# A change to a kernel

A Trainium2 kernel in raw Bass. Each change is traced through the code before it is run; then its result is given, and at the end why.

## The inputs

From the reference program:

~~~python
kernel_name = 'mk_gnn_resnorm_d1_gnn_r8_cb563f'
_drawn_inputs = setup_inputs
def setup_inputs(seed: int=0):
    np.random.seed(seed)
    _w = jnp.asarray
    def _rec_inputs():
        import jax
        import jax.numpy as jnp
        _gk = jax.random.key(seed)
        x = -0.0008691 + 1 * jax.random.normal(jax.random.fold_in(_gk, 1), (12500, 128), jnp.float32)
        _s = jax.random.randint(jax.random.fold_in(_gk, 2), (100000,), 0, 12500, jnp.int32)
        _d = jax.random.randint(jax.random.fold_in(_gk, 3), (100000,), 0, 12500, jnp.int32)
        _loop = jnp.arange(12500, dtype=jnp.int32)
        src = jnp.concatenate([_s, _d, _loop])
        dst = jnp.concatenate([_d, _s, _loop])
        _o = jnp.argsort(dst, stable=True)
        src = src[_o]
        dst = dst[_o]
        return (x, src, dst)
    x, src, dst = _rec_inputs()
    def _L0_gnn_setup():
        import jax, jax.numpy as jnp
        import numpy as np
        N_NODES = 1250
        N_EDGES = 80000
        D_IN = 128
        D_OUT = 128
        key = jax.random.key(seed)
        ks = jax.random.split(key, 8)
        x = jax.random.normal(ks[0], (N_NODES, D_IN), dtype=jnp.float32)
        edge_index = jax.random.randint(ks[1], (2, N_EDGES), 0, N_NODES, dtype=jnp.int64)
        batch = jnp.zeros((N_NODES,), dtype=jnp.int64)
        s_in = 1.0 / np.sqrt(D_IN)
        s_out = 1.0 / np.sqrt(D_OUT)
        W_lin = jax.random.uniform(ks[2], (D_OUT, D_IN), jnp.float32, -s_in, s_in)
        b_lin = jax.random.uniform(ks[3], (D_OUT,), jnp.float32, -s_in, s_in)
        W_gate = jax.random.uniform(ks[4], (1, D_IN), jnp.float32, -s_in, s_in)
        b_gate = jax.random.uniform(ks[5], (1,), jnp.float32, -s_in, s_in)
        W_out = jax.random.uniform(ks[6], (D_OUT, D_OUT), jnp.float32, -s_out, s_out)
        b_out = jax.random.uniform(ks[7], (D_OUT,), jnp.float32, -s_out, s_out)
        return {'x': x, 'edge_index': edge_index, 'batch': batch, 'W_lin': W_lin, 'b_lin': b_lin, 'W_gate': W_gate, 'b_gate': b_gate, 'W_out': W_out, 'b_out': b_out}
    _L0_gnn_all = _L0_gnn_setup()
    _L0_gnn_in = {k: v for k, v in _L0_gnn_all.items() if k in ('W_lin', 'b_lin', 'W_gate', 'b_gate', 'W_out', 'b_out')}
    del _L0_gnn_all
    return {'x': x, 'src': src, 'dst': dst, 'L0_gnn_W_lin': _L0_gnn_in['W_lin'], 'L0_gnn_b_lin': _L0_gnn_in['b_lin'], 'L0_gnn_W_gate': _L0_gnn_in['W_gate'], 'L0_gnn_b_gate': _L0_gnn_in['b_gate'], 'L0_gnn_W_out': _L0_gnn_in['W_out'], 'L0_gnn_b_out': _L0_gnn_in['b_out']}
def setup_inputs(seed=0):
    import zlib
    import numpy as np
    out = dict(_drawn_inputs(seed))
    spreads = {}
    factors = {}
    for name, (base, spread) in spreads.items():
        noise = np.random.default_rng([zlib.crc32(name.encode()), seed]).standard_normal(out[name].shape)
        drawn = base * np.exp(spread * noise) if base else spread * noise
        out[name] = jnp.asarray(drawn.astype(out[name].dtype))
    for name, factor in factors.items():
        out[name] = (out[name] * factor).astype(out[name].dtype)
    return out
~~~

## The kernel

This version passes the check below. Parts that the changes do not touch are left out, as marked.

~~~python
import numpy as np
import concourse.bass as bass
from concourse import mybir
from contextlib import ExitStack
F32 = mybir.dt.float32
BF16 = mybir.dt.bfloat16
I32 = mybir.dt.int32
ALU = mybir.AluOpType
ACT = mybir.ActivationFunctionType
AX = mybir.AxisListType
ENGINE = mybir.EngineType
P = 128
NODES, FEAT, EDGES = 12500, 128, 212500
BLOCKS = -(-NODES // P)
# ... lines 15 to 19 left out
LOG_COLS, LOG_ROWS = 7, 7
LOG_BIG = LOG_COLS + LOG_ROWS
LOG_KEYS = LOG_BIG + 3
BCOLS = 1 << LOG_COLS
# ... lines 24 to 40 left out
SET_CHUNKS = tuple(-(-n // T) for n in SET_TILES)
FIRST_CHUNK = (0, SET_CHUNKS[0])
CHUNKS = sum(SET_CHUNKS)
SET_SLOTS = tuple(n + BLOCKS - 1 for n in SET_TILES)
SET_ROUNDS = tuple(-(-n // T) for n in SET_SLOTS)
FIRST_ROUND = (0, SET_ROUNDS[0])
ROUNDS = sum(SET_ROUNDS)
RING = 5
WINDOW = 4
BATCH = 4
NB = T // BATCH
PLACES_AT = 5
WIDTH = FEAT + 1
# ... lines 54 to 60 stand in the diff
SPILLS = ((0, 40), (40, 80), (80, BLOCKS))
TURN = 3
X_PARTS = 10
BIAS_PARTS = 3
BATCHES = [(at, min(TURN, NODE_COLS - at)) for at in range(0, NODE_COLS, TURN)]
NEG = -1.0e30
FAR = 1.0e6
TINY = 1e-16
GB = 7
# ... lines 70 to 75 stand in the diff
    for h in range(SETS):
        assert KEY_COLS[h] <= COLS[h] and SET_TILES[h] * P >= P * MAIN_COLS[h] + REST_ROWS[h] and SET_TILES[h] < BIG[h] * BCOLS
        assert batches_upto(FIRST_ROUND[h] + SET_ROUNDS[h]) * BATCH - batches_upto(FIRST_ROUND[h]) * BATCH - SET_SLOTS[h] < 2
    assert SET_SLOTS[0] % BATCH == 0 and FIRST_CHUNK[1] * T * P <= KEYS[0] and TAIL_ROWS * P > SET_CHUNKS[1] * T * P - KEYS[1] + 1
    for n, (lo, hi) in enumerate(SPILLS):
        assert (SET_CHUNKS[0] + 1 + n) * T - SET_TILES[0] >= hi or hi == BLOCKS
        assert n == 0 or lo >= n * T
    assert FINAL[0][1] % GB == 0 and FINAL[0][1] <= (SET_ROUNDS[1] - 1) * T - SET_TILES[1] - 1
    assert BLOCKS % GB == 0 and GROUPS % 2 == 0 and all(batches_of(r) % 2 == 0 for r in range(ROUNDS))
# ... lines 85 to 87 left out
def chunk_of(r):
    h, n = set_of_round(r)
    return FIRST_CHUNK[h] + n if n < SET_CHUNKS[h] else None
def set_of_chunk(c):
# ... lines 92 to 104 stand in the diff
    h, n = set_of_chunk(c)
    return min(T, SET_TILES[h] - n * T)
def batches_of(r):
    h, n = set_of_round(r)
    return -(-min(T, SET_SLOTS[h] - n * T) // BATCH)
def batches_upto(r):
    return sum(batches_of(q) for q in range(r))
def slots_upto(r):
    return batches_upto(r) * BATCH
# ... lines 114 to 137 left out
def stretches(h):
    def turned(k):
        return kinds(k, ("turned", min(k - LOG_COLS, LOG_ROWS)), ("back", 1))
    here = kinds(LOG_COLS, ("signs", 1), ("rows", LOG_COLS))
    for k in range(LOG_COLS + 1, LOG_KEYS + 1):
        here += kinds(k, ("signs", 1))
        for step in kinds(k, ("big", max(0, k - LOG_BIG))):
            if 1 << k - LOG_BIG - 1 - step[2] >= JOINT[h]:
                yield by_turns(h, here, LAGS[h])
                yield [(h, 0) + step]
                here = []
# ... lines 149 to 153 left out
        here = kinds(k, ("rows", LOG_COLS))
    if h == 1:
        yield by_turns(h, here, LAGS[h])
    else:
        last = turned(LOG_KEYS)
# ... lines 159 to 171 left out
def turnings(steps):
    return [step for step in steps if step[3] in ("forth", "back")]
def as_float(bits):
    return float(np.array([bits], np.uint32).view(np.float32)[0])
def graph_attention(nc, x, src, dst, w_lin, b_lin, w_gate, b_gate, w_out, b_out, out):
    check_shapes()
    with ExitStack() as ctx:
        def sb(name, shape, dt=F32):
            return ctx.enter_context(nc.sbuf_tensor(name, shape, dt))
        def sem(name):
            return ctx.enter_context(nc.semaphore(name))
# ... lines 183 to 191 left out
        sums = nodes_sb[:, 0:BLOCKS * ROW]
# ... lines 193 to 207 left out
        ident = sb("ident", [P, P])
# ... lines 209 to 267 left out
        x_at = {g: group_in(first_keys, g * GB * FEAT) for g in range(3)}
        kept_at, x_load, kept_load = {}, {g: 0 for g in range(3)}, {}
# ... lines 270 to 278 left out
        loads_in = [3] + [len(loads) for loads in tail_loads]
        loads_in[x_load[GROUPS - 1]] += 1
        mixed = [group_in(buf, 0) for buf in late_keys]
        warm = sb("warm", [P, 1])
        kept_den, kept_max = sb("kept_den", [P, BLOCKS]), sb("kept_max", [P, BLOCKS])
        fresh_max, top_max, kept_scale, fresh_scale = (buf[:, GB * FEAT:GB * FEAT + BLOCKS] for buf in late_keys)
        none, inv_den = top_max, fresh_max
        stats = sb("stats", [P, GB, 6])
        mean_var = [sb(f"mean_var{k}", [P, GB, 2]) for k in range(2)]
        std, inv_std, shift = ([sb(f"{name}{k}", [P, GB]) for k in range(2)] for name in ("std", "inv_std", "shift"))
        bank = [ctx.enter_context(nc.psum_tensor(f"bank{k}", [P, 512], F32)) for k in range(8)]
        gate_rows = bank[5][0:T, 0:P]
        tile_pen_ps, tile_max_ps = bank[6][0:1, 384:384 + T], bank[5][0:1, 128:128 + T]
        ended_ps = bank[5][:, 256:256 + T]
        carry_ps = bank[5][0:T, 192:193]
# ... lines 294 to 300 stand in the diff
        x_loaded, weights_loaded = [sem(f"x_loaded{q}") for q in range(X_PARTS)], sem("weights_loaded")
        mixers_loaded, bias_loaded, blank_loaded, blank_row_ready = sem("mixers_loaded"), sem("bias_loaded"), sem("blank_loaded"), sem("blank_row_ready")
        bias_mixed, bias_copied, bias_step, row_bias_ready = sem("bias_mixed"), sem("bias_copied"), sem("bias_step"), sem("row_bias_ready")
        iotas_ready, consts_ready = sem("iotas_ready"), sem("consts_ready")
        nodes_turned, nodes_copied, nodes_mixed, rows_kept, ones_ready = (
            sem("nodes_turned"), sem("nodes_copied"), sem("nodes_mixed"), sem("rows_kept"), sem("ones_ready"))
        table_stored, keys_stored, zero_ready = sem("table_stored"), sem("keys_stored"), sem("zero_ready")
        wo_turned, wo_copied, wc_ready, wc_copied = sem("wo_turned"), sem("wo_copied"), sem("wc_ready"), sem("wc_copied")
        steps_done, turned, turn_copied, part_stored = (
            [[sem(f"{name}{h}{g}") for g in range(2)] for h in range(SETS)] for name in ("steps_done", "turned", "turn_copied", "part_stored"))
        columns_kept, sums_zeroed, ends_kept = sem("columns_kept"), sem("sums_zeroed"), sem("ends_kept")
        sums_kept = [sem(f"sums_kept{n}") for n in range(len(SPILLS))]
        sums_blank = sem("sums_blank")
        ends_ready, ended_summed, slots_placed = sem("ends_ready"), sem("ended_summed"), sem("slots_placed")
        rows_chosen, places_ready, drops_chosen, drops_ready = sem("rows_chosen"), sem("places_ready"), sem("drops_chosen"), sem("drops_ready")
        k3_loaded = sem("k3_loaded")
        k3_used = sem("k3_used")
        prep_done, prep_turned, prep_copied = sem("prep_done"), sem("prep_turned"), sem("prep_copied")
        first_dst_ready, first_dst_turned, first_dst_copied = sem("first_dst_ready"), sem("first_dst_turned"), sem("first_dst_copied")
        rows_gathered = [sem(f"rows_gathered{k}") for k in range(RING)]
        gates_turned, run_max_done, tile_max_turned, carry_done, carry_turned = (
            sem("gates_turned"), sem("run_max_done"), sem("tile_max_turned"), sem("carry_done"), sem("carry_turned"))
# ... lines 323 to 331 stand in the diff
        first_order, late_order = sort_orders()
        def cols_of(h, g):
            return slice(PARTS[h][g][0] * BCOLS, PARTS[h][g][1] * BCOLS)
        def turn_count(k, kind):
            return 2 * (k - LOG_COLS - 1) + (1 if kind == "forth" else 2)
# ... lines 337 to 345 stand in the diff
                return a[bass.ds(g * GB * P, GB * P), :].rearrange("(c p) f -> p c f", p=P)
            if parts == "full":
                return a[g * GB * P:g * GB * P + (GB - 1) * P, :].rearrange("(c p) f -> p c f", p=P)
            return a[NODES - LAST_ROWS:NODES, :]
        @block.sync
        def _(sp):
            def load_edges(into, edges, h, loaded):
                main = slice(EDGE_AT[h], EDGE_AT[h] + P * MAIN_COLS[h])
# ... lines 354 to 369 left out
            def load_x(g, loaded):
                if g == GROUPS - 1:
                    sp.dma_start(x_at[g][:, 0:GB - 1, :], group_of(x, g, "full")).then_inc(loaded, 16)
                    sp.dma_start(x_at[g][0:LAST_ROWS, GB - 1, :], group_of(x, g, "rest")).then_inc(loaded, 16)
                else:
                    sp.dma_start(x_at[g][:, :, :], group_of(x, g, "whole")).then_inc(loaded, 16)
# ... lines 376 to 403 left out
            for n, (lo, hi) in enumerate(SPILLS):
                sp.wait_ge(sums_added, slots_upto(SET_CHUNKS[0] + n + 1) + 2 * BATCH)
                sp.dma_start(kept_sums[:, lo * ROW:hi * ROW], sums[:, lo * ROW:hi * ROW]).then_inc(sums_kept[n], 16)
# ... lines 407 to 410 left out
            for k, loads in enumerate(tail_loads):
                sp.wait_ge(tiles_summed, last_use(CHUNKS - RING + k))
                for what, g in loads:
                    if what == "x":
                        load_x(g, tail_in[k + 1])
                    else:
                        sp.dma_start(kept_at[g], kept_sums[:, g * GB * ROW:(g + 1) * GB * ROW].rearrange("p (c f) -> p c f", f=ROW)).then_inc(tail_in[k + 1], 16)
            for g in range(GROUPS):
                sp.wait_ge(out_ready, g + 1)
                if g == GROUPS - 1:
                    sp.dma_start(group_of(out, g, "full"), x_at[g][:, 0:GB - 1, :]).then_inc(stored, 16)
                    sp.dma_start(group_of(out, g, "rest"), x_at[g][0:LAST_ROWS, GB - 1, :]).then_inc(stored, 16)
                else:
                    sp.dma_start(group_of(out, g, "whole"), x_at[g][:, :, :]).then_inc(stored, 16)
            sp.wait_ge(stored, 16 * (GROUPS + 1))
        @block.gpsimd
        def _(pool):
# ... lines 428 to 435 left out
            pool.tensor_tensor(bias_row[:, 0:FEAT], bias_row[:, 0:FEAT], bias_left[:, 0:FEAT], ALU.add).then_inc(bias_step, 1)
            steps = 1
            for k in range(BIAS_PARTS):
# ... lines 439 to 444 left out
                pool.tensor_tensor(bias_part[:, :], bias_part[:, :], ident[0:BIAS_PARTS, k:k + 1].to_broadcast([BIAS_PARTS, WIDTH]), ALU.mult).then_inc(bias_step, 1)
# ... lines 446 to 448 left out
                else:
                    pool.tensor_tensor(bias_sum[:, :], bias_sum[:, :], bias_part[:, :], ALU.add).then_inc(bias_step, 1)
# ... lines 451 to 456 left out
            for c in range(CHUNKS):
                pool.wait_ge(*((prep_copied, c + 1) if c > 0 else (first_dst_copied, 1)))
                if c >= RING:
                    pool.wait_ge(tiles_summed, last_use(c - RING))
                for t in range(tiles_of(c)):
# ... lines 462 to 474 stand in the diff
                                   fresh_scale[:, blocks].unsqueeze(2).to_broadcast([P, GB, FEAT]),
                                   ALU.mult).then_inc(pooled_ready, 1)
        @block.scalar
        def _(act):
# ... lines 479 to 481 left out
            act.dma_start(wcg[:, FEAT:], w_gate.rearrange("a n -> n a")).then_inc(weights_loaded, 16)
            act.dma_start(bias_row[:, 0:FEAT], b_out.rearrange("(a n) -> a n", a=1).partition_broadcast(BIAS_PARTS)).then_inc(bias_loaded, 16)
            act.dma_start(bias_row[:, FEAT:], b_gate.rearrange("(a n) -> a n", a=1).partition_broadcast(BIAS_PARTS)).then_inc(bias_loaded, 16)
            act.dma_start(blank_row[:, 1:WIDTH], b_out.rearrange("(a n) -> a n", a=1).partition_broadcast(P)).then_inc(blank_loaded, 16)
            act.wait_ge(wo_turned, 1)
            act.activation(wo_t[:, :], bank[6][:, 0:P], ACT.Copy).then_inc(wo_copied, 1)
            act.wait_ge(bias_mixed, 1)
            act.activation(bias_left[:, 0:FEAT], bank[5][0:BIAS_PARTS, P:2 * P], ACT.Copy).then_inc(bias_copied, 1)
            act.wait_ge(wc_ready, 1)
            act.activation(wcg[:, 0:FEAT], bank[6][:, P:2 * P], ACT.Copy).then_inc(wc_copied, 1)
            def copy_nodes(b):
# ... lines 493 to 496 left out
                act.activation(nodes_t[b % 2][:, 0:n * NODE_ROWS], bank[b % 2][:, 0:n * NODE_ROWS], ACT.Copy).then_inc(nodes_copied, 1)
            def keep_rows(b):
                at, n = BATCHES[b]
                act.wait_ge(nodes_mixed, b + 1)
                act.activation(node_rows[:, at:at + n, 1:ROW],
                               bank[2 + b % 2][0:NODE_ROWS, 0:n * WIDTH].rearrange("p (n f) -> p n f", f=WIDTH), ACT.Copy).then_inc(rows_kept, 1)
# ... lines 503 to 508 left out
            def copy_turned(h, g, k, kind, n):
                act.wait_ge(turned[h][g], turn_count(k, kind))
                cols = cols_of(h, g)
                into = (turns if kind == "forth" else rows)[h][0]
                act.activation(into[:, cols], turn_bank[g][:, 0:cols.stop - cols.start], ACT.Copy).then_inc(turn_copied[h][g], 1)
            for b in range(table_upto(0)):
                build_table(b)
            for n, step in enumerate(turnings(first_order)):
                if n == len(turnings(first_order)) - 1:
                    act.wait_ge(first_dst_turned, 1)
                    act.activation(gather_at[0][:, :], prep_ps, ACT.Copy).then_inc(first_dst_copied, 1)
# ... lines 520 to 522 left out
                if table_upto(n) == len(BATCHES) and table_upto(n - 1) < len(BATCHES):
                    act.wait_ge(blank_loaded, 16)
                    act.activation(blank_row[:, 1:WIDTH], blank_row[:, 1:WIDTH], ACT.Copy, scale=TINY).then_inc(blank_row_ready, 1)
                    act.wait_ge(blank_row_ready, 2)
                    blank_from = n + 1
                if table_upto(n) == len(BATCHES) and blank_from <= n < blank_from + BLANKS:
                    many = BLOCKS // BLANKS
                    at = (n - blank_from) * many * ROW
                    act.activation(sums[:, at:at + many * ROW].rearrange("p (b w) -> p b w", w=ROW),
                                   blank_row[:, :].unsqueeze(1).to_broadcast([P, many, ROW]), ACT.Copy).then_inc(sums_blank, 1)
            def copy_prep(c):
                act.wait_ge(prep_turned, c + 1)
                if c > 0:
                    act.activation(gather_at[c % PREPS][:, :], prep_ps, ACT.Copy)
                act.activation(tile_pen[c % PREPS][:, :], tile_pen_ps, ACT.Copy)
                act.drain().then_inc(prep_copied, 1)
            def keep_drops(r):
                act.wait_ge(drops_chosen, r + 1)
                if r >= 2:
                    act.wait_ge(sums_added, slots_upto(r - 1) + 2 * BATCH)
                act.activation(drops[r % 2][:, :], drop_ps, ACT.Exp).then_inc(drops_ready, 1)
            def keep_ends(c):
                act.activation(chunk_rows[c % RING][:, :, ROW - 1], max_ps, ACT.Copy).then_inc(ends_kept, 1)
            def weigh_batch(c, b):
                for t in range(b * BATCH, (b + 1) * BATCH):
                    row = chunk_rows[c % RING][:, t, 0:WIDTH]
                    last = act.activation(row, row, ACT.Copy, scale=weights[c % 2][:, t:t + 1])
                last.then_inc(rows_weighed, 1)
            def clear_sums(n):
                lo, hi = SPILLS[n]
                act.wait_ge(sums_kept[n], 16)
                act.wait_ge(columns_kept, n + 1)
                act.activation(sums[:, lo * ROW:hi * ROW], ones[:, 0:1].to_broadcast([P, (hi - lo) * ROW]), ACT.Copy, scale=0.0).then_inc(sums_zeroed, 1)
            def share_sets(n):
                lo, hi = FINAL[n]
# ... lines 558 to 566 stand in the diff
                many = -(-tiles_of(c) // BATCH) if c is not None else 0
                if c is not None:
# ... lines 569 to 578 stand in the diff
                        weigh_batch(c, 5 + j)
                    if j == PLACES_AT - 2 and prepared_in(r) is not None:
                        copy_prep(prepared_in(r))
                    for step in turnings(sort_slice(late_order, r, j)):
# ... lines 583 to 588 stand in the diff
                    clear_sums(1)
                    clear_sums(2)
            share_sets(1)
            act.activation(warm[:, :], eps_col[:, :], ACT.Sqrt)
            def take_root(g):
                act.wait_ge(var_ready, g + 1)
                act.activation(std[g % 2][:, :], mean_var[g % 2][:, :, 1], ACT.Sqrt, bias=eps_col[:, 0:1]).then_inc(std_ready, 1)
# ... lines 596 to 602 stand in the diff
            for g in range(GROUPS):
                if g + 1 < GROUPS:
                    take_root(g + 1)
                normalise(g)
        @block.tensor
        def _(pe):
# ... lines 609 to 611 left out
            pe.transpose(bank[6][:, 0:P], wo_sb[:, :], ident[:, :]).then_inc(wo_turned, 1)
# ... lines 613 to 615 left out
            pe.matmul(bank[5][0:BIAS_PARTS, P:2 * P], lhsT=bl_col[:, 0:1].to_broadcast([P, BIAS_PARTS]), rhs=wo_t[:, :], start=True, stop=True).then_inc(bias_mixed, 1)
            pe.matmul(bank[6][:, P:2 * P], lhsT=wl_sb[:, :], rhs=wo_t[:, :], start=True, stop=True).then_inc(wc_ready, 1)
            def turn_nodes(b):
# ... lines 619 to 624 left out
                for c in range(n):
                    last = pe.transpose(bank[b % 2][:, c * NODE_ROWS:(c + 1) * NODE_ROWS], node_x[:, at + c, :],
                                        ident[0:NODE_ROWS, 0:NODE_ROWS])
                last.then_inc(nodes_turned, 1)
            def mix_nodes(b):
# ... lines 630 to 635 left out
                for c in range(n):
                    last = pe.matmul(bank[2 + b % 2][0:NODE_ROWS, c * WIDTH:(c + 1) * WIDTH],
                                     lhsT=nodes_t[b % 2][:, c * NODE_ROWS:(c + 1) * NODE_ROWS], rhs=wcg[:, :], start=False, stop=c == n - 1)
                last.then_inc(nodes_mixed, 1)
# ... lines 640 to 649 left out
            def turn(h, g, k, kind, n):
                if kind == "forth":
                    from_ = rows[h][max(0, k - LOG_BIG) % 2]
                    pe.wait_ge(steps_done[h][g], to_cols[k])
                else:
                    from_ = turns[h][min(k - LOG_COLS, LOG_ROWS) % 2]
                    pe.wait_ge(steps_done[h][g], to_rows[k])
                cols = cols_of(h, g)
                for q in range(0, cols.stop - cols.start, P):
                    last = pe.transpose(turn_bank[g][:, q:q + P], from_[:, cols.start + q:cols.start + q + P], ident[:, :])
                last.then_inc(turned[h][g], 1)
            for b in range(table_upto(0)):
                build_table(b)
            for n, step in enumerate(turnings(first_order)):
                if n == len(turnings(first_order)) - 1:
                    pe.wait_ge(first_dst_ready, 1)
                    pe.nop(nofuse=True)
                    pe.transpose(prep_ps, dst_f[:, :], ident[0:T, 0:T]).then_inc(first_dst_turned, 1)
# ... lines 668 to 672 left out
            def turn_prep(c, rounds):
                pe.wait_ge(prep_done, c + 1)
                pe.wait_ge(*((prep_copied, c) if c > 0 else (first_dst_copied, 1)))
                if rounds:
                    pe.wait_ge(drops_ready, rounds)
                pe.nop(nofuse=True)
                if c > 0:
                    pe.transpose(prep_ps, dst_f[:, :], ident[0:T, 0:T])
                pe.transpose(tile_pen_ps, pen_tile[c % PREPS][:, P - 1:P], ident[0:T, 0:T]).then_inc(prep_turned, 1)
            def sum_ended(r):
                pe.wait_ge(ends_ready, r + 1)
                if r > 0:
                    pe.wait_ge(places_ready, r)
                pe.nop(nofuse=True)
                for k in range(WINDOW):
                    last = pe.matmul(ended_ps, lhsT=ones[0:T, :], rhs=ended[:, k, :], start=k == 0, stop=k == WINDOW - 1)
                last.then_inc(ended_summed, 1)
            def turn_softmax(r):
                c = chunk_of(r)
                pe.wait_ge(rows_gathered[c % RING], 16 * sum(tiles_of(d) for d in range(c % RING, c + 1, RING)))
                pe.nop(nofuse=True)
                pe.transpose(gate_rows, chunk_rows[c % RING][:, :, ROW - 1], ident[:, :]).then_inc(gates_turned, 1)
                pe.wait_ge(run_max_done, c + 1)
                pe.nop(nofuse=True)
                pe.transpose(tile_max_ps, run_max[:, P - 1:P], ident[0:T, 0:T]).then_inc(tile_max_turned, 1)
                pe.wait_ge(carry_done, c + 1)
                pe.nop(nofuse=True)
                pe.transpose(carry_ps, carry[0:1, 0:T], ident[0:1, 0:1]).then_inc(carry_turned, 1)
# ... lines 701 to 707 left out
                pe.transpose(max_ps, end_max[:, :], ident[0:T, 0:T]).then_inc(expo_turned, 1)
            def choose_rows(r):
                pe.wait_ge(slots_placed, r + 1)
                pe.nop(nofuse=True)
                h, n = set_of_round(r)
                for m in range(n - WINDOW + 1, n + 1):
                    last = pe.matmul(rows_ps, lhsT=row_f[(FIRST_CHUNK[h] + m) % ROW_SETS][:, :], rhs=chosen[r % 2][:, m % WINDOW, :],
                                     start=m == n - WINDOW + 1, stop=m == n)
                last.then_inc(rows_chosen, 1)
            def choose_drops(r):
                if chunk_of(r) is not None:
                    pe.wait_ge(ends_kept, chunk_of(r) + 1)
# ... lines 720 to 723 left out
                for k in range(WINDOW):
                    last = pe.matmul(drop_ps, lhsT=drop_x[k][:, :], rhs=first_slots[r % 2][:, k, :], start=k == 0, stop=k == WINDOW - 1)
                last.then_inc(drops_chosen, 1)
# ... lines 727 to 729 left out
            def sum_slots(r):
                for b in range(batches_of(r)):
                    pe.wait_ge(spread_done, batches_upto(r) + b + 1)
                    pe.wait_ge(rows_weighed, weighed_for(r, b))
                    pe.wait_ge(sums_added, slots_upto(r) + (b + 1) * BATCH)
                    if b % 2 == 0:
                        pe.nop(nofuse=True)
                        got = nc.values_load_multi_w_load_instructions(
                            pe_at[r % 2][0:1, b * BATCH:(b + 2) * BATCH], engines=[ENGINE.PE], min_val=0,
                            max_val=(RING * T - 1) * ROW, skip_runtime_bounds_check_because="a tile's place in the ring")[1]
                    for u in range(BATCH):
                        slot = (b % 2) * BATCH + u
# ... lines 742 to 748 stand in the diff
                            choose_rows(r + 1)
                    if b == PLACES_AT and prepared_in(r) is not None:
                        turn_prep(prepared_in(r), r + 1)
                    if b >= 2:
                        for step in turnings(sort_slice(late_order, r, b - 2)):
                            turn(*step)
                for j in range(batches_of(r) - 2, NB):
                    for step in turnings(sort_slice(late_order, r, j)):
                        turn(*step)
            turn_prep(0, 0)
# ... lines 759 to 786 stand in the diff
            return sign_of(k, n) if k == LOG_BIG else sign_of(k, n) * sign_of(k - 1, n)
        @block.vector
        def _(dve):
            dve.memset(zero_key[:, :], 0).then_inc(zero_ready, 1)
# ... lines 791 to 838 left out
            def prepare(c, chosen_rounds):
                k3c, par = k3, c % PREPS
                h, n = set_of_chunk(c)
                dve.wait_ge(k3_loaded, 48 * (c + 1))
                own = k3c[:, 1, :]
                dve.tensor_scalar(node_i[:, :, :], k3c[:, :, :], DST_BITS, None, ALU.logical_shift_right)
                if c > 0:
                    dve.tensor_scalar(dst_r[:, :], own, DST_MASK, None, ALU.bitwise_and)
                dve.tensor_scalar(row_r[:, :], own, DST_BITS, ROW_MASK, ALU.logical_shift_right, ALU.bitwise_and)
                dve.tensor_scalar(prev_place_i[:, :], k3c[:, 0, 0:1], DST_BITS, PLACE_MASK, ALU.logical_shift_right, ALU.bitwise_and)
                dve.tensor_scalar(block_i[:, :], k3c[:, :, :].rearrange("p a b -> p (a b)")[:, 0:2 * P:2 * P - 1], DST_BITS + PLACE_BITS, BLOCK_MASK, ALU.logical_shift_right, ALU.bitwise_and)
                dve.drain().then_inc(k3_used, 1)
                if c > 0:
                    dve.wait_ge(prep_turned, c)
                if chosen_rounds:
                    dve.wait_ge(rows_chosen, chosen_rounds)
                dve.tensor_copy(node_f[:, :, :], node_i[:, :, :])
                if c > 0:
                    dve.tensor_copy(dst_f[:, :], dst_r[:, :])
                dve.tensor_copy(row_f[c % ROW_SETS][:, :], row_r[:, :])
                dve.tensor_copy(prev_place[par][:, :], prev_place_i[:, :])
                dve.tensor_scalar(tile_ends[par][:, :], block_i[:, :], part_idx[0:T, 0:1], float(n * T), ALU.add, ALU.add)
                dve.drain()
                dve.tensor_scalar(pen_tile[par][:, :], node_f[:, 1, :], node_f[:, 0, 0:1], NEG, ALU.not_equal, ALU.mult)
                dve.tensor_tensor(pen[par][:, :, :], node_f[:, 1:2, :].to_broadcast([T, 2, P]), node_f[:, 0:3:2, :], ALU.not_equal)
                dve.drain()
                dve.tensor_scalar(pen[par][:, :, :], pen[par][:, :, :], NEG, None, ALU.mult)
                dve.tensor_scalar(goes_on[par][:, :], pen_tile[par][:, 0:1], 0.0, None, ALU.is_equal)
                dve.drain().then_inc(prep_done, 1)
# ... lines 868 to 873 left out
            def find_ended(r):
# ... lines 875 to 878 left out
                here = ends[:, :, n % WINDOW]
# ... lines 880 to 890 left out
                dve.scalar_tensor_tensor(ended[:, :, :], ends[:, 1, :].unsqueeze(2).to_broadcast([T, WINDOW, T]), float(-n * T),
                                         iota_row[0:T, 0:T].unsqueeze(1).to_broadcast([T, WINDOW, T]), ALU.add, ALU.is_lt).then_inc(ends_ready, 1)
            def place_slots(r):
                h, n = set_of_round(r)
                first = (FIRST_CHUNK[h] + n - (WINDOW - 1)) % RING * T
                dve.wait_ge(ended_summed, r + 1)
                if r >= 1:
                    dve.wait_ge(rows_chosen, r)
                at = ended_ps
                dve.tensor_tensor(chosen[r % 2][:, :, :], at[0:T, :].unsqueeze(1).to_broadcast([T, WINDOW, T]),
                                  window_at[:, n % WINDOW, :].unsqueeze(2).to_broadcast([T, WINDOW, T]), ALU.is_equal)
                dve.scalar_tensor_tensor(slot_rows[r % 2][:, :], at, float(-P), base_rows[:, :], ALU.mult, ALU.add)
                dve.scalar_tensor_tensor(dve_at[r % 2][:, :], at[0:1, :], float(-ROW), base_cols[:, :], ALU.mult, ALU.add)
                dve.tensor_scalar(place[:, :], at[0:1, :], float(first), None, ALU.add)
                dve.tensor_scalar(wraps[:, :], at[0:1, :], float(first), float(RING * T), ALU.add, ALU.is_ge)
                dve.drain().then_inc(slots_placed, 1)
                dve.scalar_tensor_tensor(slot_cols[:, :], wraps[:, :], float(-RING * T), place[:, :], ALU.mult, ALU.add)
                dve.drain()
                dve.tensor_scalar(pe_at[r % 2][:, :], slot_cols[:, :], float(ROW), None, ALU.mult)
# ... lines 910 to 928 left out
            def exchange_blocks(a, b, lo, hi, apart):
# ... lines 930 to 933 left out
                if mates:
                    near, far = slice(whole * BCOLS, (whole + mates) * BCOLS), slice((whole + apart) * BCOLS, hi * BCOLS)
# ... lines 936 to 947 left out
            def sort_step(h, g, k, kind, n):
                if kind in ("forth", "back"):
                    return
                after_last(h, g)
                a, b = (turns if kind == "turned" else rows)[h][n % 2], (turns if kind == "turned" else rows)[h][1 - n % 2]
                if kind == "short":
                    top, s = SHORT[n]
                    ins = exchange_mirrored(h, g, a, b, top) if s == top - 1 else exchange(a, b, cols_of(h, g), 1 << s)
                elif kind == "signs":
                    ins = set_signs(h, g, k)
                elif kind == "big":
                    apart = 1 << k - LOG_BIG - 1 - n
                    if apart >= JOINT[h]:
                        after_last(h, 1)
                        step_ends(h, 0, exchange_blocks(a, b, 0, BIG[h], apart))
                        step_ends(h, 1, dve.drain())
                        return
                    ins = exchange_blocks(a, b, *PARTS[h][g], apart)
                elif kind == "turned":
                    if n == 0:
                        dve.wait_ge(turn_copied[h][g], turn_count(k, "forth"))
                    ins = exchange(a, b, cols_of(h, g), 1 << min(k - LOG_COLS, LOG_ROWS) - 1 - n)
                else:
                    if n == 0 and k > LOG_COLS:
                        dve.wait_ge(turn_copied[h][g], turn_count(k, "back"))
                    ins = exchange_mirrored(h, g, a, b, k) if k == LOG_COLS and n == 0 else exchange(a, b, cols_of(h, g), 1 << LOG_COLS - 1 - n)
                step_ends(h, g, ins)
# ... lines 975 to 978 left out
            for n, step in enumerate(first_order):
# ... lines 980 to 987 left out
                if step in waits_for_turn:
                    waits_for_turn[step]()
# ... lines 990 to 994 left out
            dve.drain().then_inc(sums_added, 2 * BATCH)
# ... lines 996 to 1029 left out
            def add_slot(r, t, slot, at_col):
                here = sums[:, bass.ds(at_col, ROW)]
                dve.wait_ge(sums_added, slots_upto(r) + t + 2 * BATCH)
                dve.scalar_tensor_tensor(here, here, drops[r % 2][:, t:t + 1], tile_ps(slot), ALU.mult, ALU.add).then_inc(sums_added, 1)
# ... lines 1034 to 1052 left out
            def keep_columns(n):
                lo, hi = SPILLS[n]
                dve.wait_ge(sums_added, slots_upto(SET_CHUNKS[0] + n + 1) + 2 * BATCH)
# ... lines 1056 to 1058 left out
            def compare_maxes(n):
# ... lines 1060 to 1070 left out
                dve.drain().then_inc(maxes_ready, 1)
            def join_shares(n):
                cols = slice(*FINAL[n])
                dve.wait_ge(shares_ready, n + 1)
                dve.tensor_tensor(kept_den[:, cols], kept_den[:, cols], kept_scale[:, cols], ALU.mult)
                dve.tensor_tensor(none[:, cols], sums_of[:, cols, 0], fresh_scale[:, cols], ALU.mult)
                dve.drain()
                dve.tensor_tensor(kept_den[:, cols], kept_den[:, cols], none[:, cols], ALU.add)
                dve.drain()
                dve.reciprocal(inv_den[:, cols], kept_den[:, cols])
                dve.drain()
                dve.tensor_tensor(fresh_scale[:, cols], fresh_scale[:, cols], inv_den[:, cols], ALU.mult)
# ... lines 1083 to 1097 stand in the diff
                dve.drain().then_inc(var_ready, 1)
            def scale_and_shift(g):
                dve.wait_ge(std_ready, g + 1)
                if g >= 2:
                    dve.wait_ge(out_ready, g - 1)
                dve.reciprocal(inv_std[g % 2][:, :], std[g % 2][:, :])
                dve.drain()
                dve.scalar_tensor_tensor(shift[g % 2][:, :], mean_var[g % 2][:, :, 0], -1.0, inv_std[g % 2][:, :], ALU.mult, ALU.mult)
                dve.drain().then_inc(norm_ready, 1)
            find_places(0)
# ... lines 1108 to 1114 stand in the diff
                if r + 1 < ROUNDS:
                    find_ended(r + 1)
# ... lines 1117 to 1123 stand in the diff
                    dve.wait_ge(sums_zeroed, r - FIRST_ROUND[1] + 1)
                if r == ROUNDS - 1:
                    dve.wait_ge(sums_added, slots_upto(r) + 2 * BATCH)
                    compare_maxes(0)
# ... lines 1128 to 1134 stand in the diff
                    if b == PLACES_AT and prepared_in(r) is not None:
                        prepare(prepared_in(r), r + 2)
                    for step in sort_slice(late_order, r, b - 2):
                        sort_step(*step)
                    if r == ROUNDS - 1 and b == 3:
# ... lines 1140 to 1174 left out
~~~

## The check

Each version is built for the chip and then run in the instruction-level simulator with its race detector on. The run must end, and the outputs must be finite and agree with the reference within bounds. A version can fail by a data race, a semaphore race, a deadlock, NaN or inf, wrong values, a read of memory that it has not written, or a refusal by the build. The simulator fills memory that was never written with NaN and refuses most reads of bytes that still belong to an earlier tile.

## Change 1, to the kernel above

~~~diff
--- before.py
+++ after.py
@@ -54,7 +54,8 @@
 ROW = FEAT + 2
 NODE_ROWS, NODE_COLS = 125, 100
 SORT_ROUNDS = 13
-SORT_AHEAD = 104
+SORT_AHEAD = 64
+FIRST_AHEAD = 24
 PREPS = 3
 ROW_SETS = 5
 BLANKS = 7
@@ -70,6 +71,8 @@
 GROUPS = BLOCKS // GB
 Z = 4
 FINAL = ((0, 56), (56, BLOCKS))
+EARLY = 3
+JOINED = 4
 def check_shapes():
     assert NODE_ROWS * NODE_COLS == NODES and EDGES % P and sum(P * m + r for m, r in zip(MAIN_COLS, REST_ROWS)) == EDGES
     assert (WINDOW - 1) * T >= BLOCKS - 1 and NODES < BLOCKS * P and RING == WINDOW + 1
@@ -92,13 +95,13 @@
     h = int(c >= FIRST_CHUNK[1])
     return h, c - FIRST_CHUNK[h]
 def prepared_in(r):
-    if r + 2 < FIRST_CHUNK[1] + PREPS:
-        return r + 2
+    if r + PREPS < FIRST_CHUNK[1] + PREPS:
+        return r + PREPS
     h, n = set_of_round(r)
     c = FIRST_CHUNK[h] + n + PREPS
     return c if h == 1 and c < CHUNKS else None
 def prepared_upto(r):
-    return 2 + sum(prepared_in(q) is not None for q in range(r))
+    return PREPS + sum(prepared_in(q) is not None for q in range(r))
 def chunks_upto(r):
     return sum(chunk_of(q) is not None for q in range(r))
 def tiles_of(c):
@@ -294,7 +297,7 @@
         prep_ps, rows_ps = bank[6][:, 0:T], bank[5][:, 320:320 + T]
         expo_ps, drop_ps, max_ps = bank[6][:, T:2 * T], bank[6][:, 2 * T:3 * T], bank[6][:, 3 * T:4 * T]
         turn_bank = (bank[4], bank[7])
-        end_bank = (bank[4], bank[7], bank[5], bank[6])
+        end_bank = (bank[4], bank[7], bank[5], bank[6], bank[0], bank[1], bank[2], bank[3])
         def tile_ps(slot):
             return bank[slot // 2][:, (slot % 2) * 256:(slot % 2) * 256 + ROW]
         src_loaded, dst_loaded = ([sem(f"{name}{h}") for h in range(SETS)] for name in ("src_loaded", "dst_loaded"))
@@ -323,9 +326,9 @@
         expo_done, expo_turned, weights_ready, rows_weighed = sem("expo_done"), sem("expo_turned"), sem("weights_ready"), sem("rows_weighed")
         spread_done, tiles_summed, sums_added = sem("spread_done"), sem("tiles_summed"), sem("sums_added")
         tail_in = [sem(f"tail_in{k}") for k in range(1 + RING)]
-        x_mixed, maxes_ready, shares_ready = sem("x_mixed"), sem("maxes_ready"), sem("shares_ready")
-        kept_scaled = sem("kept_scaled")
-        dens_ready, pooled_ready, resid_ready = sem("dens_ready"), sem("pooled_ready"), sem("resid_ready")
+        x_mixed, all_mixed, maxes_ready, shares_ready = sem("x_mixed"), sem("all_mixed"), sem("maxes_ready"), sem("shares_ready")
+        kept_scaled, early_kept, early_fresh = sem("kept_scaled"), sem("early_kept"), sem("early_fresh")
+        dens_ready, pooled_ready = sem("dens_ready"), sem("pooled_ready")
         var_ready, std_ready, norm_ready, out_ready = sem("var_ready"), sem("std_ready"), sem("norm_ready"), sem("out_ready")
         stored = sem("stored")
         to_cols, to_rows, all_steps = steps_before()
@@ -337,9 +340,13 @@
         def table_upto(n):
             return min(len(BATCHES), 8 + n)
         def tail_banks(g):
-            for k, blocks in enumerate((slice(0, 4), slice(4, GB))):
+            for k, blocks in enumerate((slice(0, JOINED), slice(JOINED, GB))):
                 many = blocks.stop - blocks.start
-                yield end_bank[2 * (g % 2) + k][:, 0:many * FEAT].rearrange("p (c f) -> p c f", f=FEAT), blocks
+                yield end_bank[2 * (g % Z) + k][:, 0:many * FEAT].rearrange("p (c f) -> p c f", f=FEAT), blocks
+        def result_of(g, c):
+            if c < JOINED:
+                return mixed[g % Z][:, c, :]
+            return end_bank[2 * (g % Z) + 1][:, (c - JOINED) * FEAT:(c - JOINED + 1) * FEAT]
         block = ctx.enter_context(nc.Block())
         def group_of(a, g, parts):
             if parts == "whole":
@@ -462,13 +469,15 @@
                     pool.indirect_dma_start(out=chunk_rows[c % RING][:, t, :], out_offset=None, in_=table[:, :],
                                             in_offset=bass.IndirectOffsetOnAxis(ap=gather_at[c % PREPS][:, t:t + 1], axis=0)
                                             ).then_inc(rows_gathered[c % RING], 16)
-            for g in range(GROUPS):
+            pool.wait_ge(maxes_ready, 2)
+            for g in range(EARLY, GROUPS):
                 blocks = slice(g * GB, (g + 1) * GB)
                 pool.wait_ge(dens_ready, 1 if blocks.stop <= FINAL[0][1] else 2)
                 pool.wait_ge(tail_in[kept_load[g]], 16 * loads_in[kept_load[g]])
                 pool.tensor_tensor(kept_at[g][:, :, 1:WIDTH], kept_at[g][:, :, 1:WIDTH],
                                    kept_scale[:, blocks].unsqueeze(2).to_broadcast([P, GB, FEAT]), ALU.mult).then_inc(kept_scaled, 1)
                 if g >= Z:
+                    pool.wait_ge(all_mixed, g - Z + 1)
                     pool.wait_ge(out_ready, g - Z + 1)
                 here = sums[:, g * GB * ROW:(g + 1) * GB * ROW].rearrange("p (c w) -> p c w", w=ROW)
                 pool.tensor_tensor(mixed[g % Z], here[:, :, 1:WIDTH],
@@ -558,9 +567,22 @@
                 act.wait_ge(maxes_ready, n + 1)
                 act.activation(kept_scale[:, lo:hi], kept_scale[:, lo:hi], ACT.Exp)
                 act.activation(fresh_scale[:, lo:hi], fresh_scale[:, lo:hi], ACT.Exp).then_inc(shares_ready, 1)
+            def scale_early(g):
+                act.wait_ge(tail_in[kept_load[g]], 16 * loads_in[kept_load[g]])
+                for c in range(GB):
+                    n = g * GB + c
+                    last = act.activation(kept_at[g][:, c, 1:WIDTH], kept_at[g][:, c, 1:WIDTH], ACT.Copy, scale=kept_scale[:, n:n + 1])
+                last.then_inc(early_kept, 1)
+                for c in range(GB):
+                    n = g * GB + c
+                    last = act.activation(mixed[g][:, c, :], sums[:, n * ROW + 1:n * ROW + WIDTH], ACT.Copy, scale=fresh_scale[:, n:n + 1])
+                last.then_inc(early_fresh, 1)
             copy_prep(0)
             copy_prep(1)
-            for step in turnings(late_order[:SORT_AHEAD]):
+            for step in turnings(late_order[:FIRST_AHEAD]):
+                copy_turned(*step)
+            copy_prep(2)
+            for step in turnings(late_order[FIRST_AHEAD:SORT_AHEAD]):
                 copy_turned(*step)
             for r in range(ROUNDS):
                 c = chunk_of(r)
@@ -569,10 +591,10 @@
                     act.wait_ge(expo_turned, c + 1)
                     act.activation(weights[c % 2][:, :], expo_ps, ACT.Exp).then_inc(weights_ready, 1)
                     keep_ends(c)
+                    act.wait_ge(weights_ready, c + 1)
+                    weigh_batch(c, 0)
                 keep_drops(r)
-                if c is not None:
-                    act.wait_ge(weights_ready, c + 1)
-                for b in range(min(6, many)):
+                for b in range(1, min(6, many)):
                     weigh_batch(c, b)
                 for j in range(NB):
                     if 6 <= 5 + j < many:
@@ -583,6 +605,9 @@
                         copy_turned(*step)
                 if r == ROUNDS - 1:
                     share_sets(0)
+                    act.wait_ge(dens_ready, 1)
+                    for g in range(EARLY):
+                        scale_early(g)
                 if r == FIRST_ROUND[1] - 1:
                     clear_sums(0)
                 if r == FIRST_ROUND[1]:
@@ -596,7 +621,7 @@
             def normalise(g):
                 act.wait_ge(norm_ready, g + 1)
                 for c in range(GB):
-                    act.activation(x_at[g][:, c, :], mixed[g % Z][:, c, :], ACT.Identity,
+                    act.activation(x_at[g][:, c, :], result_of(g, c), ACT.Identity,
                                    scale=inv_std[g % 2][:, c:c + 1], bias=shift[g % 2][:, c:c + 1])
                 act.drain().then_inc(out_ready, 1)
             take_root(0)
@@ -742,7 +767,7 @@
                         last = pe.matmul(tile_ps(slot), lhsT=spread[:, slot, :], rhs=ring[:, bass.ds(got[slot], ROW)],
                                          start=True, stop=True)
                     last.then_inc(tiles_summed, 1)
-                    if chunk_of(r) is None and r + 1 < ROUNDS:
+                    if r + 1 < ROUNDS:
                         if b == 1:
                             sum_ended(r + 1)
                         if b == 3:
@@ -759,28 +784,34 @@
             sum_ended(0)
             choose_rows(0)
             turn_prep(1, 0)
-            for step in turnings(late_order[:SORT_AHEAD]):
+            for step in turnings(late_order[:FIRST_AHEAD]):
+                turn(*step)
+            turn_prep(2, 0)
+            for step in turnings(late_order[FIRST_AHEAD:SORT_AHEAD]):
                 turn(*step)
             for r in range(ROUNDS):
                 if chunk_of(r) is not None:
-                    sum_ended(r + 1)
                     turn_softmax(r)
                 choose_drops(r)
-                if chunk_of(r) is not None:
-                    choose_rows(r + 1)
                 sum_slots(r)
             pe.wait_ge(places_ready, ROUNDS)
             pe.wait_ge(drops_ready, ROUNDS)
             for g in range(GROUPS):
                 pe.wait_ge(tail_in[x_load[g]], 16 * loads_in[x_load[g]])
-                pe.wait_ge(kept_scaled, g + 1)
-                if g >= 2:
-                    pe.wait_ge(resid_ready, g - 1)
+                pe.wait_ge(*((early_kept, g + 1) if g < EARLY else (kept_scaled, g - EARLY + 1)))
+                if g == 2:
+                    pe.wait_ge(sums_added, slots_upto(ROUNDS) + 2 * BATCH)
+                if g >= Z:
+                    pe.wait_ge(out_ready, g - Z + 1)
                 pe.nop(nofuse=True)
-                for ps, blocks in tail_banks(g):
-                    pe.matmul(ps, lhsT=ident[:, :], rhs=x_at[g][:, blocks, :], start=True, stop=False)
-                    last = pe.matmul(ps, lhsT=ident[:, :], rhs=kept_at[g][:, blocks, 1:WIDTH], start=False, stop=True)
-                last.then_inc(x_mixed, 1)
+                (near, near_blocks), (far, far_blocks) = tail_banks(g)
+                pe.matmul(near, lhsT=ident[:, :], rhs=x_at[g][:, near_blocks, :], start=True, stop=False)
+                pe.matmul(near, lhsT=ident[:, :], rhs=kept_at[g][:, near_blocks, 1:WIDTH], start=False, stop=True).then_inc(x_mixed, 1)
+                pe.matmul(far, lhsT=ident[:, :], rhs=x_at[g][:, far_blocks, :], start=True, stop=False)
+                pe.matmul(far, lhsT=ident[:, :], rhs=kept_at[g][:, far_blocks, 1:WIDTH], start=False, stop=False)
+                pe.wait_ge(*((early_fresh, g + 1) if g < EARLY else (pooled_ready, g - EARLY + 1)))
+                pe.nop(nofuse=True)
+                pe.matmul(far, lhsT=ident[:, :], rhs=mixed[g % Z][:, far_blocks, :], start=False, stop=True).then_inc(all_mixed, 1)
         def sign_of(k, n):
             return 1 if k == LOG_KEYS or n >> (k - LOG_BIG) & 1 else -1
         def flip_of(k, n):
@@ -1083,15 +1114,17 @@
                 dve.tensor_tensor(kept_scale[:, cols], kept_scale[:, cols], inv_den[:, cols], ALU.mult)
                 dve.drain().then_inc(dens_ready, 1)
             def join(g):
-                dve.wait_ge(pooled_ready, g + 1)
+                dve.wait_ge(*((early_fresh, g + 1) if g < EARLY else (pooled_ready, g - EARLY + 1)))
                 dve.wait_ge(x_mixed, g + 1)
-                for ps, blocks in tail_banks(g):
-                    here = mixed[g % Z][:, blocks, :]
-                    dve.tensor_tensor(here, here, ps, ALU.add)
-                dve.drain().then_inc(resid_ready, 1)
+                (near, blocks), _ = tail_banks(g)
+                here = mixed[g % Z][:, blocks, :]
+                dve.tensor_tensor(here, here, near, ALU.add)
+                dve.drain()
             def measure(g):
                 for c in range(GB):
-                    dve.bn_stats(stats[:, c, :], mixed[g % Z][:, c, :])
+                    if c == JOINED:
+                        dve.wait_ge(all_mixed, g + 1)
+                    dve.bn_stats(stats[:, c, :], result_of(g, c))
                 dve.drain()
                 for c in range(GB):
                     dve.bn_aggr(mean_var[g % 2][:, c, :], stats[:, c, :])
@@ -1108,7 +1141,10 @@
             at = {}
             for b in range(2):
                 spread_batch(0, b, at)
-            for step in late_order[:SORT_AHEAD]:
+            for step in late_order[:FIRST_AHEAD]:
+                sort_step(*step)
+            prepare(2, 1)
+            for step in late_order[FIRST_AHEAD:SORT_AHEAD]:
                 sort_step(*step)
             for r in range(ROUNDS):
                 end = batches_of(r)
@@ -1117,7 +1153,6 @@
                 if chunk_of(r) is not None:
                     softmax(chunk_of(r))
                 if chunk_of(r) is not None:
-                    place_slots(r + 1)
                     dve.wait_ge(weights_ready, chunk_of(r) + 1)
                 dve.wait_ge(drops_ready, r + 1)
                 if 0 <= r - FIRST_ROUND[1] < len(SPILLS):
@@ -1128,7 +1163,7 @@
                 for b in range(2, max(end, PLACES_AT + 1)):
                     if b < end:
                         spread_batch(r, b, at, (r, b - 2))
-                    if b == 3 and chunk_of(r) is None and r + 1 < ROUNDS:
+                    if b == 3 and r + 1 < ROUNDS:
                         place_slots(r + 1)
                     if b == PLACES_AT and r + 1 < ROUNDS:
                         find_places(r + 1)
~~~

### Trace

1. Hunks in order.
   - Constants: `SORT_AHEAD` 104 to 64, new `FIRST_AHEAD`, `EARLY`, `JOINED`.
   - `prepared_in` and `prepared_upto` now run `PREPS` = 3 chunks ahead.
   - `end_bank` grows to eight banks; `tail_banks` indexes by `g % Z`; `result_of` is new.
   - Semaphores: `all_mixed`, `early_kept`, `early_fresh` arrive; `resid_ready` goes.
   - Pool: waits `maxes_ready` 2, starts at group 3, adds an `all_mixed` wait.
   - ACT: `scale_early`, `copy_prep(2)`, `weigh_batch(c, 0)` before `keep_drops`, `normalise` reads `result_of`.
   - PE: in chunk rounds `sum_ended(r + 1)` and `choose_rows(r + 1)` move into `sum_slots` at b 1 and 3; `turn_prep(2, 0)` is added; the tail is rebuilt.
   - DVE: `join` and `measure` change, `prepare(2, 1)` is added, `place_slots(r + 1)` moves to b 3.

2. Sizes. `T` is left out. The asserts give `3*T >= 97` and, from `SPILLS`, `40 >= T`. The first spill with `hi` = 40 needs T = 40 if chunks fill closely, so NB = 10. `SET_TILES` is left out too. 639 and about 1022 satisfy the printed asserts: 639 + 97 = 736 slots, which is 19 rounds, 16 with chunks, and the last round holds 16 slots, or 4 batches (even). Set 1 has 1119 slots in 28 rounds, and 27·40 − 1022 − 1 = 57 ≥ 56. So FIRST_CHUNK[1] = 16 and FIRST_ROUND[1] = 19 are inferred.

3. Does preparing three ahead overwrite a live slot? At r = 0 chunk 3 goes to par 0, after `softmax(0)`. Its row set is 3, and `prepare(…, r + 2)` waits `rows_chosen` 2, so `choose_rows(1)`, reading sets 3, 4, 0, 1, is done. A middle trip, r = 7, writes set 10 % 5 = 0; `choose_rows(8)` reads chunks 5 to 8, sets 0 to 3, and is waited for. At r = 15 chunk 18 goes to set 3, which held chunk 13, last read by `choose_rows(16)`, also waited for. At r = 16 to 18 nothing is prepared; r = 19 resumes with chunk 19. No chunk is skipped.

4. Does chunk 16 need sorted late keys too early? It is prepared at r = 13, and `SORT_ROUNDS` = 13 suggests slices in rounds 0 to 12. `sort_slice` and the sync stores are left out, so this stands on the inferred size.

5. Start-up. DVE runs 24 steps, `prepare(2, 1)`, then 40. PE runs the turns of 24, `turn_prep(2, 0)`, the rest. ACT runs `copy_turned`, `copy_prep(2)`, the rest. The orders agree. `rows_chosen` 1 comes from `choose_rows(0)`, already issued. `prep_done` 3, `prep_turned` 3, `prep_copied` 3 follow in turn.

6. Can the moved placing deadlock? PE at b = 1 needs `ends_ready` r + 2, given by `find_ended(r + 1)` at the top of the DVE round, and `places_ready` r + 1, from the round before. DVE at b = 3 waits `ended_summed` r + 2. PE batch 3 needs `sums_added` slots_upto(r) + 16, that is eight slots, and DVE adds batches 0 and 1 by b = 3. `choose_rows(r + 1)` then gives `rows_chosen` r + 2 before DVE's b = 5. No cycle.

7. ACT's early weighing: `weights_ready` c + 1 is waited before `weigh_batch(c, 0)`, and `range(1, min(6, many))` does the rest once. With no chunk, `range(1, 0)` is empty. Counts of `rows_weighed` are unchanged.

8. Which wait left with the block removed at the top of PE's round? Before, `sum_ended(r + 1)` came first and carried `pe.wait_ge(places_ready, r)` with its argument r + 1, so PE held until `places_ready` r + 1 before `turn_softmax(r)` wrote `gate_rows`, `tile_max_ps` and `carry_ps`. Those lie in bank 5, as `rows_ps` does. DVE consumes `rows_ps` between `rows_chosen` and `places_ready`. The body of `find_places` is left out, but PE's waiting on `places_ready` in `sum_ended` (for r > 0) before its bank 5 write, and on `places_ready, ROUNDS` before the tail reuses bank 5, points to that reader. Now `turn_softmax(r)` waits only on `rows_gathered` before its first transpose.

9. Is another wait enough? In a full round r − 1, PE's batches 6 to 9 wait `spread_done` counts that DVE raises only after `find_places(r)` at b = 5. For r = 7, batch 6 of round 6 comes after `find_places(7)`, so PE is ordered. For r = 0, `prepare(2, 1)` lies behind `find_places(0)` and `turn_prep(2, 0)` waits for it. Both close.

10. The set change, r = 19. Round 18 has 4 batches. DVE's loop runs `range(2, max(4, 6))`: b = 3 does `place_slots(19)` and b = 5 does `find_places(19)`. PE runs b = 0 to 3, and at b = 3 `choose_rows(19)` raises `rows_chosen` to 20. There is no batch 6, `prepared_in(18)` is None, and the sort is over. PE goes straight to `turn_softmax(19)`. Chunk 16 was prepared at r = 13, so its gathers into ring slot 1 are long complete and the `rows_gathered` wait is met at once. PE transposes into `bank[5][0:T, 0:P]` while DVE, released by the same `rows_chosen`, reads `bank[5][:, 320:360]`. Partitions 0 to 39 share quadrants. The Trainium skill's PSUM page says that a TensorE write and a VectorE read of one bank and quadrant collide even at disjoint columns. Nothing printed orders them. The old text did, through `sum_ended(20)`. This is a finding.

11. The tail, banks. Group 2 takes banks 0 and 1, which `tile_ps` used; the wait on `sums_added` slots_upto(ROUNDS) + 8 closes it, and group 3 on banks 2 and 3 follows. Group 4 reuses banks 4 and 7 after `out_ready` 1, behind DVE's and ACT's reads. A far bank stays open across one wait, with only its own group in it. 4·128 = 512 and 3·128 = 384 columns fit. `bn_stats` and `activation` each read one PSUM operand, which is legal.

12. The tail, SBUF. ACT's `scale_early(0..2)` waits `dens_ready` 1 and touches blocks 0 to 20, below 56, which the last round no longer adds to by the `FINAL` assert. PE reads the far blocks of `mixed` while `join` writes the near ones: disjoint. Pool's group 4 waits `all_mixed` 1 and `out_ready` 1. Groups 3 onward count `kept_scaled` and `pooled_ready` from 1, matching `g - EARLY + 1`. `take_root(1)` needs only groups 0 and 1, so there is no cycle. The values are still x + kept + fresh.

13. Weighing. The tail and the prefetch hold. The one ordering that vanished with its block is the `places_ready` guard before `turn_softmax` after the short round 18. It rests on the inferred batch count and on the unseen `find_places` reading `rows_ps`, both well supported. The forecast is a PSUM bank conflict on bank 5 between PE and DVE.

Verdict before the run: it fails with a data race (chance of passing: 36 in 100).

### Result

The version failed with a data race.

~~~text
PsumBankConflict: PSUM bank conflict (core 0): DVE READ(bank5) and the earlier PE WRITE(bank5) both use PSUM bank 5, partitions 0-31, and nothing orders them: the earlier instruction is PE instruction #1588 and engine DVE is only synchronized with PE instructions through #1587.
Prior Instruction I-15568 :  PE Matmult out=[dt.float32@bank5_set:[[512, 40], [1, 128]]] in=[dt.float32@ident_set:[[128, 128], [1, 128]], dt.float32@ring_set+5329:[[26000, 128], [130, 40]]] start_tensor_calc=True stop_tensor_calc=True is_transpose=True tile_size=(128, 64) tile_position=(0, 0)  update:S[gates_turned]++1
Current Instruction I-36049 : DVE TensorTensor wait:S[rows_chosen]>=20 out=[dt.float32@places1_set:[[40, 128], [1, 40]]] in=[dt.float32@bank5_set+320:[[512, 128], [1, 40]], dt.float32@slot_rows1_set:[[40, 128], [1, 40]]] op=AluOpType.subtract 
~~~

## Trying a fix

Step 10 found this. PE #1588 is the `gates_turned` transpose of `turn_softmax(19)` into bank 5; the DVE subtract waiting on `rows_chosen` 20 reads bank 5 from column 320. PE needs `places_ready` 20 before that transpose, without moving `sum_ended` back.

~~~diff
--- before.py
+++ after.py
@@ -716,4 +716,5 @@
                 c = chunk_of(r)
                 pe.wait_ge(rows_gathered[c % RING], 16 * sum(tiles_of(d) for d in range(c % RING, c + 1, RING)))
+                pe.wait_ge(places_ready, r + 1)
                 pe.nop(nofuse=True)
                 pe.transpose(gate_rows, chunk_rows[c % RING][:, :, ROW - 1], ident[:, :]).then_inc(gates_turned, 1)
~~~

`find_places(r)` likely raises `places_ready` to r + 1 after its bank 5 reads, so the transpose follows them. The matching `choose_rows(r)` is already issued, and DVE reaches `find_places(r)` before `softmax` of that round, so no cycle appears. The main risk is a second fault hidden until now in the set change or the rebuilt tail; the traced waits there look sufficient. Chance of passing: 77 in 100.

The patched version passed the check.

The run confirms that one `places_ready` wait before the `gate_rows` transpose removes the reported conflict and that no other fault shows in the simulator; the patched version was not run on a chip. It cures the fault. By step 9 full rounds already had this order, so the wait gives up only the overlap after the short round. A wait for the same count after round 18's last batch would give the same order; it was not run. Where `find_places` raises `places_ready`, and where `spread_batch` raises `spread_done` for step 9, was inferred from left-out lines.

## Why change 1 failed

Two engines must not use one PSUM bank and 32-partition quadrant at once, even at disjoint columns: that is the rule of the Trainium skill's PSUM page. Before the change, the `places_ready` wait inside `sum_ended(r + 1)`, at the top of each chunk round, kept PE's softmax transposes behind DVE's read. On a chip (not run) an overlap raises `PSUM_COLLISION` and mostly spoils the read, so the harm is real when the timing meets.

The trace in hindsight. Step 10 decided it, prepared by step 8; it named the round, both accesses and the bank before the run. T = 40, 16 chunks and 19 rounds in step 2 were inferred with `SET_TILES` left out; the widths of 40 and the stride 26000 = 5·40·130 in the message agree with T = 40, and its `rows_chosen` 20 agrees with a fault at round 19. Step 8 inferred that the unseen `find_places` reads `rows_ps`; the subtract from bank5+320 bears out that DVE reads it after `rows_chosen`. Step 4 rested on left-out sort slices. The patched version keeps the three-ahead preparation and the new tail that steps 3, 11 and 12 traced.

To carry over. When a call is moved later on its engine, list the waits inside it and, for each access that now comes before them, find what else orders it, above all after a short round where no later batch supplies the order.
